# A change to a kernel

A Trainium2 kernel in Tile. Each change is traced through the code before it is run; then its result is given, and at the end why.

## The inputs

From the reference program:

~~~python
kernel_name = 'mk_xattn_ffn_d1_seqx_r4_11aa29'
~~~

The reference program's inputs, by name, type and shape:

~~~text
x: float32 [8, 512, 256]
ctx_2048: float32 [8, 512, 512]
mask_BxS2_fk1: float32 [8, 512]
L0_xattn_W_src: float32 [512, 512]
L0_xattn_b_src: float32 [512]
L0_xattn_W_tgt: float32 [256, 256]
L0_xattn_b_tgt: float32 [256]
L0_xattn_W_out: float32 [256, 512]
L0_xattn_b_out: float32 [256]
L0_ffn_gate_w: float32 [16, 256]
L0_ffn_w_gate: float32 [16, 256, 128]
L0_ffn_w_up: float32 [16, 256, 128]
L0_ffn_w_down: float32 [16, 128, 256]
L0_ffn_sw_gate: float32 [256, 128]
L0_ffn_sw_up: float32 [256, 128]
L0_ffn_sw_down: float32 [128, 256]
~~~

## The kernel

This version passes the check below.

~~~python
import math
from contextlib import ExitStack
import concourse.bass as bass
import concourse.tile as tile
from concourse import mybir
from concourse.masks import make_identity
from concourse._compat import with_exitstack
F32 = mybir.dt.float32
F32R = mybir.dt.float32r
F16 = mybir.dt.float16
BF16 = mybir.dt.bfloat16
I32 = mybir.dt.int32
AF = mybir.ActivationFunctionType
ALU = mybir.AluOpType
AX = mybir.AxisListType
PSUM = bass.MemoryType.PSUM
DRAM = bass.MemoryType.DRAM
@with_exitstack
def kernel_body(
    ctx: ExitStack,
    tc: tile.TileContext,
    x: bass.AP,
    cx: bass.AP,
    mask: bass.AP,
    W_src: bass.AP,
    b_src: bass.AP,
    W_tgt: bass.AP,
    b_tgt: bass.AP,
    W_out: bass.AP,
    b_out: bass.AP,
    gate_w: bass.AP,
    w_gate: bass.AP,
    w_up: bass.AP,
    w_down: bass.AP,
    sw_gate: bass.AP,
    sw_up: bass.AP,
    sw_down: bass.AP,
    out: bass.AP,
):
    nc = tc.nc
    P = 128
    B, S, D = x.shape
    CS = cx.shape[2]
    NH = 8
    HD = D // NH
    NT = S // P
    KC = CS // P
    E, _, H = w_gate.shape
    NE = E + 1
    TOPK = 8
    SCALE = 1.0 / math.sqrt(HD)
    LSH = 10.0 * math.log(2.0)
    NEG = -1.0e30
    EPS = 1e-5
    NSLOT = 8
    VW = 97
    WN = 1536
    FB = 1
    const = ctx.enter_context(tc.tile_pool(name="const", bufs=1))
    dram = ctx.enter_context(tc.tile_pool(name="dram", bufs=2, space=DRAM))
    small = ctx.enter_context(tc.tile_pool(name="small", bufs=2))
    ident = const.tile([P, P], F32, name="ident")
    make_identity(nc, ident)
    lsh = const.tile([P, 1], F32, name="lsh")
    nc.vector.memset(lsh, LSH)
    def rsqrt(dst, src, n, parts=P):
        half = small.tile([P, 8], F32, tag="rs_h", name="rs_h")[:parts, :n]
        tmp = small.tile([P, 8], F32, tag="rs_t", name="rs_t")[:parts, :n]
        itm = small.tile([P, 8], I32, tag="rs_i", name="rs_i")[:parts, :n]
        nc.vector.tensor_scalar(half, src, -0.5, None, ALU.mult)
        nc.vector.tensor_scalar(itm, src.bitcast(I32), 1, None, ALU.logical_shift_right)
        nc.vector.tensor_scalar(dst.bitcast(I32), itm, -1, 0x5F3759DF, ALU.mult, ALU.add)
        for _ in range(3):
            nc.vector.tensor_tensor(tmp, dst, dst, ALU.mult)
            nc.vector.tensor_tensor(tmp, tmp, half, ALU.mult)
            nc.vector.scalar_tensor_tensor(dst, tmp, 1.5, dst, ALU.add, ALU.mult)
    def ln_stats(xb):
        st = small.tile([P, NT, 6], F32, tag="ln_st", name="ln_st")
        mv = small.tile([P, NT, 2], F32, tag="ln_mv", name="ln_mv")
        ve = small.tile([P, NT], F32, tag="ln_ve", name="ln_ve")
        rs = small.tile([P, NT], F32, tag="ln_rs", name="ln_rs")
        for c in range(NT):
            nc.vector.bn_stats(st[:, c, :], xb[:, c, :])
            nc.vector.bn_aggr(mv[:, c, :], st[:, c, :])
        nc.vector.tensor_scalar(ve, mv[:, :, 1], EPS, None, ALU.add)
        rsqrt(rs, ve, NT)
        return mv, rs
    def split(hi, lo, src, hi_eng="act", lo_eng="dve"):
        if hi_eng == "act":
            nc.scalar.copy(hi, src)
        elif hi_eng == "dve":
            nc.vector.tensor_copy(hi, src)
        else:
            nc.gpsimd.tensor_scalar(hi, src, 1.0, None, ALU.mult)
        eng = nc.vector if lo_eng == "dve" else nc.gpsimd
        eng.tensor_tensor(lo, src, hi.bitcast(F32), ALU.subtract)
    def mm3(ps, lh, ll, rh, rl, start, stop):
        nc.tensor.matmul(ps, ll, rh, start=start, stop=False)
        nc.tensor.matmul(ps, lh, rl, start=False, stop=False)
        nc.tensor.matmul(ps, lh, rh, start=False, stop=stop)
    gwh = const.tile([P, 2, E], F32R, name="gwh")
    gwl = const.tile([P, 2, E], F32R, name="gwl")
    wpool = ctx.enter_context(tc.tile_pool(name="wpool", bufs=1))
    ap = ctx.enter_context(tc.tile_pool(name="ap", bufs=1))
    psS = ctx.enter_context(tc.tile_pool(name="psS", bufs=2, space=PSUM))
    pso = ctx.enter_context(tc.tile_pool(name="pso", bufs=1, space=PSUM))
    psm = ctx.enter_context(tc.tile_pool(name="psm", bufs=1, space=PSUM))
    psy = ctx.enter_context(tc.tile_pool(name="psy", bufs=1, space=PSUM))
    psg = ctx.enter_context(tc.tile_pool(name="psgu", bufs=1, space=PSUM))
    def misc(name):
        return psm.tile([P, 512], F32, tag="misc", name=name)
    def row(name, dt=F32, parts=P):
        return ap.tile([P, S], dt, tag="row", name=name, bufs=4)[:parts, :]
    def stage(name):
        return ap.tile([P, S], F32R, tag="stage", name=name, bufs=4)
    def n4(name):
        return ap.tile([P, NT, D], F32, tag="n4", name=name, bufs=2)
    xt = {}
    cxt = {}
    def load_x(b):
        xt[b] = ap.tile([P, NT, D], F32, tag="x", name=f"x{b}", bufs=3)
        nc.sync.dma_start(xt[b], x[b].rearrange("(c p) d -> p c d", p=P))
    def load_ctx(b):
        t = []
        for g in range(2):
            th = ap.tile([P, 2, CS], F32, tag="cx", name=f"cx{b}{g}", bufs=2)
            nc.sync.dma_start(th, cx[b, g * 256 : (g + 1) * 256, :].rearrange("(c p) f -> p c f", p=P))
            t += [th[:, 0, :], th[:, 1, :]]
        cxt[b] = t
    wsh = wpool.tile([P, KC, 2 * D], F32R, name="wsh")
    wsl = wpool.tile([P, KC, 2 * D], F32R, name="wsl")
    wth = wpool.tile([P, 2, D], F32R, name="wth")
    wtl = wpool.tile([P, 2, D], F32R, name="wtl")
    woh = wpool.tile([P, 4, D], F32R, name="woh")
    wol = wpool.tile([P, 4, D], F32R, name="wol")
    bkc = wpool.tile([P, 2], F32, name="bkc")
    bvc = wpool.tile([P, 2], F32, name="bvc")
    bqc = wpool.tile([P, 2], F32, name="bqc")
    bob = wpool.tile([P, D], F32, name="bob")
    mrow = dram.tile([B, S], F32, name="mrow", bufs=1)
    wdr = dram.tile([NE, P, WN], F32, name="wdr", bufs=1)
    load_x(0)
    load_ctx(0)
    wt_n = ap.tile([P, 2, D], F32, tag="x", name="wt_n", bufs=3)
    nc.sync.dma_start(wt_n, W_tgt.rearrange("(c p) f -> p c f", p=P))
    ws_n = []
    for g in range(2):
        t = n4(f"ws_n{g}").rearrange("p c d -> p (c d)").rearrange("p (c f) -> p c f", c=2)
        nc.sync.dma_start(t, W_src[g * 256 : (g + 1) * 256, :].rearrange("(c p) f -> p c f", p=P))
        ws_n += [t[:, 0, :], t[:, 1, :]]
    wo_n = ap.tile([P, 2, 2 * D], F32, tag="x", name="wo_n", bufs=3)
    nc.sync.dma_start(wo_n, W_out.rearrange("(c p) f -> p c f", p=P))
    with nc.allow_non_contiguous_dma("bias columns"):
        nc.sync.dma_start(bkc, b_src[0:D].rearrange("(c p) -> p c", p=P))
        nc.sync.dma_start(bvc, b_src[D : 2 * D].rearrange("(c p) -> p c", p=P))
        nc.sync.dma_start(bqc, b_tgt.rearrange("(c p) -> p c", p=P))
    nc.sync.dma_start(bob, b_out.unsqueeze(0).to_broadcast([P, D]))
    m8 = row("m8", parts=B)
    nc.sync.dma_start(m8, mask)
    nc.vector.tensor_scalar(m8, m8, 0.0, NEG, ALU.is_equal, ALU.mult)
    nc.sync.dma_start(mrow, m8)
    gw_n = row("gw_n", parts=E)[:, :D]
    nc.sync.dma_start(gw_n, gate_w)
    kst = [ap.tile([99, S], F32R, name=f"kst{i}") for i in range(NSLOT)]
    qst = [ap.tile([99, S], F32R, name=f"qst{i}") for i in range(NSLOT)]
    for i in range(NSLOT):
        nc.gpsimd.memset(kst[i][96:99, :].bitcast(F32), 1.0)
        nc.gpsimd.memset(qst[i][96:99, :].bitcast(F32), 1.0)
    v3s = [ap.tile([P, NT, NH, VW], BF16, name=f"v3_{i}") for i in range(2)]
    for i in range(2):
        nc.gpsimd.memset(v3s[i][:, :, :, HD : HD + 1], 1.0)
    def transposed(name, ins, n):
        ps = misc(name)
        for i, a in enumerate(ins):
            nc.tensor.transpose(ps[:, i * P : (i + 1) * P], a, ident)
        return ps[:, :n]
    for ic in range(2):
        ps = transposed(f"wtT{ic}", [wt_n[:, oc, ic * P : (ic + 1) * P] for oc in range(2)], D)
        split(wth[:, ic, :], wtl[:, ic, :], ps)
    for ic in range(KC):
        ps = transposed(f"wsT{ic}", [ws_n[oc][:, ic * P : (ic + 1) * P] for oc in range(4)], 2 * D)
        split(wsh[:, ic, :], wsl[:, ic, :], ps)
    for ic in range(4):
        ps = transposed(f"woT{ic}", [wo_n[:, oc, ic * P : (ic + 1) * P] for oc in range(2)], D)
        split(woh[:, ic, :], wol[:, ic, :], ps)
    onesf = row("onesf")[:, :P]
    nc.vector.memset(onesf, 1.0)
    bvf = row("bvf")[:, :D]
    bvh = stage("bvh")[:, :D]
    bvl = stage("bvl")[:, :D]
    for c in range(2):
        nc.vector.tensor_scalar(bvf[:, c * P : (c + 1) * P], onesf, bvc[:, c : c + 1], None, ALU.mult)
    split(bvh, bvl, bvf)
    psb = misc("psb")
    for c in range(2):
        mm3(psb[:, :D], bvh[:, c * P : (c + 1) * P], bvl[:, c * P : (c + 1) * P], woh[:, 2 + c, :], wol[:, 2 + c, :], c == 0, c == 1)
    nc.vector.tensor_tensor(bob, psb[:, :D], bob, ALU.add)
    gsq = row("gsq", parts=E)[:, :D]
    gss = small.tile([E, 1], F32, name="gss")
    grs = small.tile([E, 1], F32, name="grs")
    nc.vector.tensor_tensor(gsq, gw_n, gw_n, ALU.mult)
    nc.vector.tensor_reduce(gss, gsq, AX.X, ALU.add)
    nc.vector.tensor_scalar(gss, gss, 1e-24, None, ALU.max)
    rsqrt(grs, gss, 1, E)
    nc.vector.tensor_scalar(gw_n, gw_n, grs, None, ALU.mult)
    psgw = misc("psgw")
    for c in range(2):
        nc.tensor.transpose(psgw[:, c * E : (c + 1) * E], gw_n[:, c * P : (c + 1) * P], ident[:E, :E])
    split(gwh.rearrange("p c e -> p (c e)"), gwl.rearrange("p c e -> p (c e)"), psgw[:, : 2 * E])
    def prep_w(e):
        sg, su, sd = (w_gate[e], w_up[e], w_down[e]) if e < E else (sw_gate, sw_up, sw_down)
        raw = row(f"raw{e}")
        r4 = raw.rearrange("p (k j h) -> p k j h", k=2, j=2)
        rawd = row(f"rawd{e}")[:, :D]
        nc.sync.dma_start(r4[:, :, 0, :], sg.rearrange("(k p) h -> p k h", p=P))
        nc.sync.dma_start(r4[:, :, 1, :], su.rearrange("(k p) h -> p k h", p=P))
        nc.sync.dma_start(rawd, sd)
        w = wtile(f"wp{e}")
        split(w[:, 0:512], w[:, 512:1024], raw)
        split(w[:, 1024:1280], w[:, 1280:1536], rawd)
        nc.sync.dma_start(wdr[e], w.bitcast(F32))
    def wtile(name):
        return ap.tile([P, WN], F32R, tag="w", name=name, bufs=3)
    st = {}
    def prep_x(b):
        xb = xt[b]
        mv, rs = ln_stats(xb)
        xn = n4(f"xn{b}")
        for c in range(NT):
            nc.vector.tensor_scalar(xn[:, c, :], xb[:, c, :], mv[:, c, 0:1], rs[:, c : c + 1], ALU.subtract, ALU.mult)
        xh = ap.tile([P, 2, S], F32R, tag="xh", name=f"xh{b}")
        xl = ap.tile([P, 2, S], F32R, tag="xl", name=f"xl{b}")
        for k in range(2):
            ps = transposed(f"xT{b}{k}", [xn[:, c, k * P : (k + 1) * P] for c in range(NT)], S)
            split(xh[:, k, :], xl[:, k, :], ps)
        for c in range(NT):
            nc.gpsimd.tensor_tensor(xb[:, c, :], xb[:, c, :], bob, ALU.add)
        st[b] = {"xh": xh, "xl": xl}
    def prep_ctx(b):
        t = cxt[b]
        ch = ap.tile([P, KC, S], F32R, tag="ch", name=f"ch{b}")
        cl = ap.tile([P, KC, S], F32R, tag="cl", name=f"cl{b}")
        for c in range(NT):
            ps = transposed(f"cT{b}{c}", [t[c][:, k * P : (k + 1) * P] for k in range(KC)], S)
            p3 = ps.rearrange("p (k s) -> p k s", k=KC)
            split(ch[:, :, c * P : (c + 1) * P], cl[:, :, c * P : (c + 1) * P], p3)
        st[b]["ch"], st[b]["cl"] = ch, cl
    def slot(b, h):
        return (b * NH + h) % NSLOT
    def proj_q(b, m):
        s = st[b]
        mb = row(f"mb{b}{m}")
        nc.sync.dma_start(mb, mask[b : b + 1, :].to_broadcast([P, S]))
        ps = misc(f"q{b}{m}")
        for k in range(2):
            mm3(ps, wth[:, k, m * P : (m + 1) * P], wtl[:, k, m * P : (m + 1) * P], s["xh"][:, k, :], s["xl"][:, k, :], k == 0, k == 1)
        nc.vector.scalar_tensor_tensor(mb, ps, bqc[:, m : m + 1], mb, ALU.add, ALU.mult)
        qh = stage(f"qh{b}{m}")
        ql = stage(f"ql{b}{m}")
        split(qh, ql, mb, "act", "pool")
        for j in range(4):
            sl = slot(b, 4 * m + j)
            r = slice(j * HD, (j + 1) * HD)
            nc.sync.dma_start(qst[sl][0:32, :].bitcast(F32), qh[r, :].bitcast(F32))
            nc.sync.dma_start(qst[sl][32:64, :].bitcast(F32), qh[r, :].bitcast(F32))
            nc.sync.dma_start(qst[sl][64:96, :].bitcast(F32), ql[r, :].bitcast(F32))
    def proj_k(b, m):
        s = st[b]
        ps = misc(f"k{b}{m}")
        for k in range(KC):
            mm3(ps, wsh[:, k, m * P : (m + 1) * P], wsl[:, k, m * P : (m + 1) * P], s["ch"][:, k, :], s["cl"][:, k, :], k == 0, k == KC - 1)
        kh = stage(f"kh{b}{m}")
        kl = stage(f"kl{b}{m}")
        nc.scalar.activation(kh, ps, AF.Identity, bias=bkc[:, m : m + 1])
        nc.vector.scalar_tensor_tensor(kl, ps, bkc[:, m : m + 1], kh.bitcast(F32), ALU.add, ALU.subtract)
        for j in range(4):
            sl = slot(b, 4 * m + j)
            r = slice(j * HD, (j + 1) * HD)
            nc.sync.dma_start(kst[sl][0:32, :].bitcast(F32), kh[r, :].bitcast(F32))
            nc.sync.dma_start(kst[sl][32:64, :].bitcast(F32), kl[r, :].bitcast(F32))
            nc.sync.dma_start(kst[sl][64:96, :].bitcast(F32), kh[r, :].bitcast(F32))
            nc.sync.dma_start(kst[sl][96:97, :].bitcast(F32), mrow[b : b + 1, :])
    def proj_v(b, g):
        s = st[b]
        ps = misc(f"v{b}{g}")
        for i in range(2):
            c = 2 * g + i
            for k in range(KC):
                mm3(ps[:, i * D : (i + 1) * D], s["ch"][:, k, c * P : (c + 1) * P], s["cl"][:, k, c * P : (c + 1) * P], wsh[:, k, D : 2 * D], wsl[:, k, D : 2 * D], k == 0, k == KC - 1)
        v3 = v3s[b % 2]
        pv = ps.rearrange("p (i h d) -> p i h d", i=2, h=NH)
        cs = slice(2 * g, 2 * g + 2)
        b1 = v3[:, cs, :, 0:HD]
        b2 = v3[:, cs, :, HD + 1 : 2 * HD + 1]
        b3 = v3[:, cs, :, 2 * HD + 1 : 3 * HD + 1]
        r1 = row(f"vr{b}{g}").rearrange("p (i h d) -> p i h d", i=2, h=NH)
        nc.scalar.copy(b1, pv)
        nc.vector.tensor_tensor(r1, pv, b1, ALU.subtract)
        nc.vector.tensor_copy(b2, r1)
        nc.gpsimd.tensor_tensor(b3, r1, b2, ALU.subtract)
    def out_proj(b, nm, lh, ll, wk):
        xb = xt[b]
        for g in range(2):
            ps = misc(f"{nm}{b}{g}")
            for i in range(2):
                c = 2 * g + i
                for k in range(2):
                    mm3(ps[:, i * D : (i + 1) * D], lh[k][:, c * P : (c + 1) * P], ll[k][:, c * P : (c + 1) * P], woh[:, wk + k, :], wol[:, wk + k, :], k == 0, k == 1)
            xg = xb[:, 2 * g : 2 * g + 2, :].rearrange("p c d -> p (c d)")
            nc.vector.tensor_tensor(xg, ps, xg, ALU.add)
    def xpart(b):
        s = st[b]
        out_proj(b, "xo", [s["xh"][:, k, :] for k in range(2)], [s["xl"][:, k, :] for k in range(2)], 0)
    def scores_max(b, h):
        sl = slot(b, h)
        if h % 4 == 0:
            st[b][f"nm{h // 4}"] = small.tile([P, NT, 4], F32, tag="nm", name=f"nm{b}{h}")
        nm = st[b][f"nm{h // 4}"]
        for c in range(NT):
            ps = psS.tile([P, S], F32, tag="s", name=f"s1_{b}{h}{c}")
            nc.tensor.matmul(ps, qst[sl][0:97, c * P : (c + 1) * P], kst[sl][0:97, :], start=True, stop=True)
            nc.vector.tensor_reduce(nm[:, c, h % 4 : h % 4 + 1], ps, AX.X, ALU.max, negate=True)
    def max_rows(b, g):
        nm = st[b][f"nm{g}"]
        mx = small.tile([P, NT, 4, 2], F32R, tag="mx", name=f"mx{b}{g}")
        nc.vector.tensor_copy(mx[:, :, :, 0], nm)
        nc.vector.tensor_tensor(mx[:, :, :, 1], nm, mx[:, :, :, 0].bitcast(F32), ALU.subtract)
        ps = misc(f"mT{b}{g}")
        for c in range(NT):
            nc.tensor.transpose(ps[:8, c * P : (c + 1) * P], mx[:, c].rearrange("p h j -> p (h j)").bitcast(F32), ident)
        mt = row(f"mt{b}{g}", F32, 8)
        nc.scalar.copy(mt.bitcast(F32R), ps[:8, :])
        for j in range(4):
            nc.sync.dma_start(qst[slot(b, 4 * g + j)][97:99, :].bitcast(F32), mt[2 * j : 2 * j + 2, :])
    def probs(b, h):
        sl = slot(b, h)
        P4 = []
        for c in range(NT):
            ps = psS.tile([P, S], F32, tag="s", name=f"s2_{b}{h}{c}")
            nc.tensor.matmul(ps, kst[sl][0:99, c * P : (c + 1) * P], qst[sl][0:99, :], start=True, stop=True)
            p32 = row(f"p32_{b}{h}{c}")
            ph = ap.tile([P, S], F16, tag="ph", name=f"ph_{b}{h}{c}", bufs=6)
            pl = ap.tile([P, S], F16, tag="pl", name=f"pl_{b}{h}{c}", bufs=6)
            nc.scalar.activation(p32, ps, AF.Exp, bias=lsh, scale=SCALE)
            nc.scalar.activation(ph, ps, AF.Exp, bias=lsh, scale=SCALE)
            nc.gpsimd.tensor_tensor(pl, p32, ph, ALU.subtract)
            P4.append((ph, pl))
        return P4
    def attend(b, h, P4):
        s = st[b]
        v3 = v3s[b % 2]
        if h == 0:
            s["on"] = n4(f"on{b}")
        on = s["on"]
        po = pso.tile([P, NT, P], F32, tag="o", name=f"o{b}{h}")
        for k, (ph, pl) in enumerate(P4):
            for c in range(NT):
                nc.tensor.matmul(po[:, c, 0:VW], ph[:, c * P : (c + 1) * P], v3[:, k, h, :], start=(k == 0 and c == 0), stop=False, skip_group_check=True)
                nc.tensor.matmul(po[:, c, 0 : 2 * HD + 1], pl[:, c * P : (c + 1) * P], v3[:, k, h, 0 : 2 * HD + 1], start=False, stop=(k == NT - 1), skip_group_check=True)
        oc = ap.tile([P, NT, VW], F32, tag="oc", name=f"oc{b}{h}", bufs=2)
        nc.scalar.copy(oc, po[:, :, 0:VW])
        r = small.tile([P, NT, 1], F32, tag="orc", name=f"orc{b}{h}")
        nc.vector.reciprocal(r, oc[:, :, HD : HD + 1])
        t = ap.tile([P, NT, HD], F32, tag="ot", name=f"ot{b}{h}", bufs=2)
        nc.vector.tensor_tensor(t, oc[:, :, HD + 1 : 2 * HD + 1], oc[:, :, 2 * HD + 1 : VW], ALU.add)
        nc.vector.tensor_tensor(t, t, oc[:, :, 0:HD], ALU.add)
        nc.vector.tensor_tensor(on[:, :, h * HD : (h + 1) * HD], t, r.to_broadcast([P, NT, HD]), ALU.mult)
    def finish(b):
        on = st[b]["on"]
        oh, ol = [], []
        for k in range(2):
            ps = transposed(f"oT{b}{k}", [on[:, c, k * P : (k + 1) * P] for c in range(NT)], S)
            oh.append(stage(f"oh{b}{k}"))
            ol.append(stage(f"ol{b}{k}"))
            split(oh[k], ol[k], ps)
        out_proj(b, "oo", oh, ol, 2)
    fs = {}
    def ffn_prep(b):
        xb = xt[b]
        mv, rs = ln_stats(xb)
        xf = n4(f"xf{b}")
        for c in range(NT):
            nc.vector.tensor_scalar(xf[:, c, :], xb[:, c, :], mv[:, c, 0:1], rs[:, c : c + 1], ALU.subtract, ALU.mult)
        fh = ap.tile([P, 2, S], F32R, tag="fh", name=f"fh{b}", bufs=FB)
        fl = ap.tile([P, 2, S], F32R, tag="fl", name=f"fl{b}", bufs=FB)
        for k in range(2):
            ps = transposed(f"fT{b}{k}", [xf[:, c, k * P : (k + 1) * P] for c in range(NT)], S)
            split(fh[:, k, :], fl[:, k, :], ps)
        ss = small.tile([P, NT], F32, tag="ss", name=f"ss{b}")
        rn = small.tile([P, NT], F32, tag="rn", name=f"rn{b}")
        nc.vector.tensor_tensor(ss, rs, rs, ALU.mult)
        nc.vector.scalar_tensor_tensor(ss, ss, float(D), mv[:, :, 1], ALU.mult, ALU.mult)
        nc.vector.tensor_scalar(ss, ss, 1e-24, None, ALU.max)
        rsqrt(rn, ss, NT)
        lg = misc(f"lg{b}")[:, : NT * E].rearrange("p (c e) -> p c e", c=NT)
        for c in range(NT):
            for k in range(2):
                mm3(lg[:, c, :], fh[:, k, c * P : (c + 1) * P], fl[:, k, c * P : (c + 1) * P], gwh[:, k, :], gwl[:, k, :], k == 0, k == 1)
        sc = small.tile([P, NT, E], F32, tag="sc", name=f"sc{b}")
        nc.vector.tensor_tensor(sc, lg, rn.unsqueeze(2).to_broadcast([P, NT, E]), ALU.mult)
        nc.scalar.activation(sc, sc, AF.Tanh, scale=0.5)
        nc.vector.tensor_scalar(sc, sc, 0.5, 0.5, ALU.mult, ALU.add)
        t8 = small.tile([P, NT, TOPK], F32, tag="t8", name=f"t8{b}")
        rep = small.tile([P, NT, E], F32, tag="rep", name=f"rep{b}")
        for c in range(NT):
            nc.vector.max(t8[:, c, :], sc[:, c, :])
            nc.vector.match_replace(rep[:, c, :], t8[:, c, :], sc[:, c, :], 0.0)
        sm = small.tile([P, NT], F32, tag="sm", name=f"sm{b}")
        nc.vector.tensor_reduce(sm, t8, AX.X, ALU.add)
        nc.vector.tensor_scalar(sm, sm, 2.0, None, ALU.mult)
        nc.vector.reciprocal(sm, sm)
        nc.vector.tensor_tensor(sc, sc, rep, ALU.subtract)
        nc.vector.tensor_tensor(sc, sc, sm.unsqueeze(2).to_broadcast([P, NT, E]), ALU.mult)
        pc = misc(f"gT{b}")
        for c in range(NT):
            nc.tensor.transpose(pc[:E, c * P : (c + 1) * P], sc[:, c, :], ident)
        ct = row(f"ct{b}", parts=E)
        nc.scalar.copy(ct, pc[:E, :])
        cd = dram.tile([E, S], F32, tag="cd", name=f"cd{b}")
        nc.sync.dma_start(cd, ct)
        fs[b] = [fh, fl, cd, None, None]
    def up(b, e):
        fh, fl, cd = fs[b][:3]
        w = wtile(f"w{b}_{e}")
        nc.sync.dma_start(w.bitcast(F32), wdr[e])
        if e < E:
            cb = ap.tile([P, S], F32, tag="cb", name=f"cb{b}_{e}", bufs=3)
            nc.sync.dma_start(cb, cd[e : e + 1, :].to_broadcast([P, S]))
        g = psg.tile([P, S], F32, tag="g", name=f"g{b}_{e}")
        u = psg.tile([P, S], F32, tag="u", name=f"u{b}_{e}")
        for j, ps in ((0, g), (1, u)):
            for k in range(2):
                o = (2 * k + j) * H
                mm3(ps, w[:, o : o + H], w[:, 512 + o : 512 + o + H], fh[:, k, :], fl[:, k, :], k == 0, k == 1)
        a = ap.tile([P, S], F32, tag="act", name=f"act{b}_{e}", bufs=3)
        nc.scalar.activation(a, g, AF.Tanh, scale=0.5)
        nc.vector.scalar_tensor_tensor(a, a, 1.0, g, ALU.add, ALU.mult)
        if e < E:
            nc.gpsimd.tensor_tensor(a, a, cb, ALU.mult)
            nc.vector.tensor_tensor(a, u, a, ALU.mult)
        else:
            nc.vector.scalar_tensor_tensor(a, a, 0.5, u, ALU.mult, ALU.mult)
        hh = ap.tile([P, S], F32R, tag="hh", name=f"hh{b}_{e}", bufs=2)
        hl = ap.tile([P, S], F32R, tag="hl", name=f"hl{b}_{e}", bufs=2)
        split(hh, hl, a, "act", "dve")
        return w, hh, hl
    def down(b, e, w, hh, hl):
        y = fs[b][3]
        for c in range(NT):
            cs = slice(c * P, (c + 1) * P)
            o = y[:, c, :]
            nc.tensor.matmul(o, hl[:, cs], w[:, 1024:1280], start=(e == 0 and c % 2 == 0), stop=False, skip_group_check=True)
            nc.tensor.matmul(o, hh[:, cs], w[:, 1280:1536], start=False, stop=False, skip_group_check=True)
            nc.tensor.matmul(o, hh[:, cs], w[:, 1024:1280], start=False, stop=(e == NE - 1), skip_group_check=True)
    def expert(b, e):
        f = fs[b]
        if e == 0:
            f[3] = psy.tile([P, NT, D], F32, tag="y", name=f"y{b}")
        cur = (b, e, *up(b, e))
        if f[4] is not None:
            down(*f[4])
        f[4] = cur
        if e == NE - 1:
            down(*cur)
            xb = xt[b]
            for c in range(0, NT, 2):
                nc.vector.tensor_tensor(xb[:, c : c + 2, :], f[3][:, c : c + 2, :], xb[:, c : c + 2, :], ALU.add)
            nc.sync.dma_start(out[b].rearrange("(c p) d -> p c d", p=P), xb)
    units = [(b, e) for b in range(B) for e in range(NE)]
    done = [0]
    def experts(n, last):
        for _ in range(n):
            if done[0] < len(units) and units[done[0]][0] <= last:
                expert(*units[done[0]])
                done[0] += 1
    prep_x(0)
    prep_ctx(0)
    proj_q(0, 0)
    proj_k(0, 0)
    proj_v(0, 0)
    proj_v(0, 1)
    load_x(1)
    load_ctx(1)
    xpart(0)
    for h in range(4):
        scores_max(0, h)
    max_rows(0, 0)
    pend = None
    we = 0
    for b in range(B):
        nb = b + 1 < B
        for h in range(NH):
            if h == 0:
                proj_q(b, 1)
                proj_k(b, 1)
            cur = (b, h, probs(b, h))
            if pend is not None:
                attend(*pend)
            pend = cur
            if h == 0:
                if b > 0:
                    finish(b - 1)
                    if b > 1:
                        experts(NE, b - 2)
                    ffn_prep(b - 1)
            elif h == 1:
                scores_max(b, 4)
                scores_max(b, 5)
            elif h == 2:
                scores_max(b, 6)
                scores_max(b, 7)
                max_rows(b, 1)
            if nb:
                if h == 2:
                    st[b + 1] = {}
                    prep_x(b + 1)
                elif h == 3:
                    prep_ctx(b + 1)
                    if b + 2 < B:
                        load_x(b + 2)
                        load_ctx(b + 2)
                elif h == 4:
                    proj_q(b + 1, 0)
                    proj_k(b + 1, 0)
                elif h == 5:
                    proj_v(b + 1, 0)
                    scores_max(b + 1, 0)
                    scores_max(b + 1, 1)
                elif h == 6:
                    scores_max(b + 1, 2)
                    scores_max(b + 1, 3)
                    max_rows(b + 1, 0)
                    proj_v(b + 1, 1)
                elif h == 7:
                    xpart(b + 1)
            if b == 0:
                for _ in range(3 if h == 0 else 2):
                    if we < NE:
                        prep_w(we)
                        we += 1
            else:
                experts(3 if h == 1 else 2, b - 1)
    attend(*pend)
    finish(B - 1)
    experts(NE, B - 2)
    ffn_prep(B - 1)
    experts(NE, B - 1)
_INS = ['x', 'ctx_2048', 'mask_BxS2_fk1', 'L0_xattn_W_src', 'L0_xattn_b_src', 'L0_xattn_W_tgt', 'L0_xattn_b_tgt', 'L0_xattn_W_out', 'L0_xattn_b_out', 'L0_ffn_gate_w', 'L0_ffn_w_gate', 'L0_ffn_w_up', 'L0_ffn_w_down', 'L0_ffn_sw_gate', 'L0_ffn_sw_up', 'L0_ffn_sw_down']
_OUTS = [((8, 512, 256), 'float32')]
def kernel(**inputs):
    import numpy as _np
    import concourse.bacc as _bacc
    import concourse.tile as _tile
    from concourse import mybir as _mybir
    from concourse.bass_utils import run_bass_kernel_spmd as _run
    nc = _bacc.Bacc("TRN2", target_bir_lowering=False, num_devices=1)
    arrays, args = {}, []
    for name in _INS:
        a = _np.ascontiguousarray(inputs[name])
        if a.dtype.kind in "iu":
            a = a.astype(_np.int64)
        arrays[f"in_{name}_dram"] = a
        args.append(nc.dram_tensor(f"in_{name}_dram", a.shape, _mybir.dt.from_np(a.dtype), kind="ExternalInput").ap())
    for i, (shape, dtype) in enumerate(_OUTS):
        dt = _mybir.dt.from_np(_np.dtype(dtype))
        args.append(nc.dram_tensor(f"out_{i}_dram", shape, dt, kind="ExternalOutput").ap())
    with _tile.TileContext(nc) as tc:
        kernel_body(tc, *args)
    r = _run(nc, [arrays], core_ids=[0])
    got = tuple(r.results[0][f"out_{i}_dram"] for i in range(len(_OUTS)))
    return got[0]
~~~

## The check

Each version is built for the chip and then run in the instruction-level simulator with its race detector on. The run must end, and the outputs must be finite and agree with the reference within bounds. A version can fail by a data race, a semaphore race, a deadlock, NaN or inf, wrong values, a read of memory that it has not written, or a refusal by the build. The simulator fills memory that was never written with NaN and refuses most reads of bytes that still belong to an earlier tile. Tile gives a tile its slot at its first write; tiles of one tag take their slots in the order in which the code first writes them, while other ready work may be reordered; a deadlock over slots is found when the kernel is built. The race detector takes semaphore waits and drains, with what follows from them, as order. Queue order serves between TensorE's matmuls and transposes, except in the row-tile case below; on another engine it does not order a compute instruction's write after an earlier compute instruction's read, whatever the distance. It also counts as data races, when nothing orders them, two engines on one PSUM bank and 32-partition quadrant, reads included; two matmuls from different row tiles of one tiling mode into one bank and quadrant; and two Pool instructions in which different Q7 cores both read or both write the same 16 partitions, the cores being counted from each operand's start partition. A wait on an engine's compute instruction covers its earlier compute instructions. Most reads of SBUF or PSUM bytes last written under another tensor's name are refused, padding included.

## Change 1, to the kernel above

~~~diff
--- before.py
+++ after.py
@@ -52,10 +52,9 @@
     LSH = 10.0 * math.log(2.0)
     NEG = -1.0e30
     EPS = 1e-5
-    NSLOT = 8
     VW = 97
     WN = 1536
-    FB = 1
+    FB = 2
     const = ctx.enter_context(tc.tile_pool(name="const", bufs=1))
     dram = ctx.enter_context(tc.tile_pool(name="dram", bufs=2, space=DRAM))
     small = ctx.enter_context(tc.tile_pool(name="small", bufs=2))
@@ -102,15 +101,13 @@
     gwl = const.tile([P, 2, E], F32R, name="gwl")
     wpool = ctx.enter_context(tc.tile_pool(name="wpool", bufs=1))
     ap = ctx.enter_context(tc.tile_pool(name="ap", bufs=1))
-    psS = ctx.enter_context(tc.tile_pool(name="psS", bufs=2, space=PSUM))
-    pso = ctx.enter_context(tc.tile_pool(name="pso", bufs=1, space=PSUM))
-    psm = ctx.enter_context(tc.tile_pool(name="psm", bufs=1, space=PSUM))
+    psm = ctx.enter_context(tc.tile_pool(name="psm", bufs=4, space=PSUM))
     psy = ctx.enter_context(tc.tile_pool(name="psy", bufs=1, space=PSUM))
     psg = ctx.enter_context(tc.tile_pool(name="psgu", bufs=1, space=PSUM))
     def misc(name):
         return psm.tile([P, 512], F32, tag="misc", name=name)
     def row(name, dt=F32, parts=P):
-        return ap.tile([P, S], dt, tag="row", name=name, bufs=4)[:parts, :]
+        return ap.tile([P, S], dt, tag="row", name=name, bufs=2)[:parts, :]
     def stage(name):
         return ap.tile([P, S], F32R, tag="stage", name=name, bufs=4)
     def n4(name):
@@ -122,10 +119,10 @@
         nc.sync.dma_start(xt[b], x[b].rearrange("(c p) d -> p c d", p=P))
     def load_ctx(b):
         t = []
-        for g in range(2):
-            th = ap.tile([P, 2, CS], F32, tag="cx", name=f"cx{b}{g}", bufs=2)
-            nc.sync.dma_start(th, cx[b, g * 256 : (g + 1) * 256, :].rearrange("(c p) f -> p c f", p=P))
-            t += [th[:, 0, :], th[:, 1, :]]
+        for c in range(NT):
+            th = ap.tile([P, CS], F32, tag="cx", name=f"cx{b}{c}", bufs=2)
+            nc.sync.dma_start(th, cx[b, c * P : (c + 1) * P, :])
+            t.append(th)
         cxt[b] = t
     wsh = wpool.tile([P, KC, 2 * D], F32R, name="wsh")
     wsl = wpool.tile([P, KC, 2 * D], F32R, name="wsl")
@@ -137,7 +134,8 @@
     bvc = wpool.tile([P, 2], F32, name="bvc")
     bqc = wpool.tile([P, 2], F32, name="bqc")
     bob = wpool.tile([P, D], F32, name="bob")
-    mrow = dram.tile([B, S], F32, name="mrow", bufs=1)
+    kscr = dram.tile([2 * B, 67, 4, S], F32, name="kscr", bufs=1)
+    qscr = dram.tile([2 * B, 65, 4, S], F32, name="qscr", bufs=1)
     wdr = dram.tile([NE, P, WN], F32, name="wdr", bufs=1)
     load_x(0)
     load_ctx(0)
@@ -158,17 +156,16 @@
     m8 = row("m8", parts=B)
     nc.sync.dma_start(m8, mask)
     nc.vector.tensor_scalar(m8, m8, 0.0, NEG, ALU.is_equal, ALU.mult)
-    nc.sync.dma_start(mrow, m8)
+    o16 = row("o16", parts=16)
+    nc.gpsimd.memset(o16, 1.0)
+    for g in range(2):
+        nc.sync.dma_start(kscr[:, 64].rearrange("(b g) j s -> b g j s", g=2)[:, g], m8.unsqueeze(1).to_broadcast([B, 4, S]))
+    nc.sync.dma_start(kscr[:, 65:67].rearrange("n r j s -> n (r j) s"), o16.unsqueeze(1).to_broadcast([16, 8, S]))
+    nc.sync.dma_start(qscr[:, 64], o16.unsqueeze(1).to_broadcast([16, 4, S]))
     gw_n = row("gw_n", parts=E)[:, :D]
     nc.sync.dma_start(gw_n, gate_w)
-    kst = [ap.tile([99, S], F32R, name=f"kst{i}") for i in range(NSLOT)]
-    qst = [ap.tile([99, S], F32R, name=f"qst{i}") for i in range(NSLOT)]
-    for i in range(NSLOT):
-        nc.gpsimd.memset(kst[i][96:99, :].bitcast(F32), 1.0)
-        nc.gpsimd.memset(qst[i][96:99, :].bitcast(F32), 1.0)
-    v3s = [ap.tile([P, NT, NH, VW], BF16, name=f"v3_{i}") for i in range(2)]
-    for i in range(2):
-        nc.gpsimd.memset(v3s[i][:, :, :, HD : HD + 1], 1.0)
+    v3 = ap.tile([P, NT, NH, VW], BF16, name="v3")
+    nc.gpsimd.memset(v3[:, :, :, HD : HD + 1], 1.0)
     def transposed(name, ins, n):
         ps = misc(name)
         for i, a in enumerate(ins):
@@ -183,9 +180,9 @@
     for ic in range(4):
         ps = transposed(f"woT{ic}", [wo_n[:, oc, ic * P : (ic + 1) * P] for oc in range(2)], D)
         split(woh[:, ic, :], wol[:, ic, :], ps)
-    onesf = row("onesf")[:, :P]
+    onesf = ap.tile([P, S], F32, tag="p32", name="onesf", bufs=3)[:, :P]
     nc.vector.memset(onesf, 1.0)
-    bvf = row("bvf")[:, :D]
+    bvf = ap.tile([P, S], F32, tag="p32", name="bvf", bufs=3)[:, :D]
     bvh = stage("bvh")[:, :D]
     bvl = stage("bvl")[:, :D]
     for c in range(2):
@@ -209,7 +206,7 @@
     split(gwh.rearrange("p c e -> p (c e)"), gwl.rearrange("p c e -> p (c e)"), psgw[:, : 2 * E])
     def prep_w(e):
         sg, su, sd = (w_gate[e], w_up[e], w_down[e]) if e < E else (sw_gate, sw_up, sw_down)
-        raw = row(f"raw{e}")
+        raw = ap.tile([P, S], F32, tag="p32", name=f"raw{e}", bufs=3)
         r4 = raw.rearrange("p (k j h) -> p k j h", k=2, j=2)
         rawd = row(f"rawd{e}")[:, :D]
         nc.sync.dma_start(r4[:, :, 0, :], sg.rearrange("(k p) h -> p k h", p=P))
@@ -245,8 +242,9 @@
             p3 = ps.rearrange("p (k s) -> p k s", k=KC)
             split(ch[:, :, c * P : (c + 1) * P], cl[:, :, c * P : (c + 1) * P], p3)
         st[b]["ch"], st[b]["cl"] = ch, cl
-    def slot(b, h):
-        return (b * NH + h) % NSLOT
+    def stack(b, h):
+        q, k = st[b][f"stk{h // 4}"]
+        return q[:, h % 4, :], k[:, h % 4, :]
     def proj_q(b, m):
         s = st[b]
         mb = row(f"mb{b}{m}")
@@ -258,12 +256,13 @@
         qh = stage(f"qh{b}{m}")
         ql = stage(f"ql{b}{m}")
         split(qh, ql, mb, "act", "pool")
-        for j in range(4):
-            sl = slot(b, 4 * m + j)
-            r = slice(j * HD, (j + 1) * HD)
-            nc.sync.dma_start(qst[sl][0:32, :].bitcast(F32), qh[r, :].bitcast(F32))
-            nc.sync.dma_start(qst[sl][32:64, :].bitcast(F32), qh[r, :].bitcast(F32))
-            nc.sync.dma_start(qst[sl][64:96, :].bitcast(F32), ql[r, :].bitcast(F32))
+        n = 2 * b + m
+        nc.sync.dma_start(qscr[n, 0:32].rearrange("r j s -> j r s"), qh.bitcast(F32))
+        nc.sync.dma_start(qscr[n, 32:64].rearrange("r j s -> j r s"), ql.bitcast(F32))
+        t = ap.tile([99, 4, S], F32R, tag="qst", name=f"qst{b}{m}", bufs=2)
+        nc.sync.dma_start(t[0:32].bitcast(F32), qscr[n, 0:32])
+        nc.sync.dma_start(t[32:97].bitcast(F32), qscr[n])
+        s[f"q{m}"] = t
     def proj_k(b, m):
         s = st[b]
         ps = misc(f"k{b}{m}")
@@ -273,13 +272,13 @@
         kl = stage(f"kl{b}{m}")
         nc.scalar.activation(kh, ps, AF.Identity, bias=bkc[:, m : m + 1])
         nc.vector.scalar_tensor_tensor(kl, ps, bkc[:, m : m + 1], kh.bitcast(F32), ALU.add, ALU.subtract)
-        for j in range(4):
-            sl = slot(b, 4 * m + j)
-            r = slice(j * HD, (j + 1) * HD)
-            nc.sync.dma_start(kst[sl][0:32, :].bitcast(F32), kh[r, :].bitcast(F32))
-            nc.sync.dma_start(kst[sl][32:64, :].bitcast(F32), kl[r, :].bitcast(F32))
-            nc.sync.dma_start(kst[sl][64:96, :].bitcast(F32), kh[r, :].bitcast(F32))
-            nc.sync.dma_start(kst[sl][96:97, :].bitcast(F32), mrow[b : b + 1, :])
+        n = 2 * b + m
+        nc.sync.dma_start(kscr[n, 32:64].rearrange("r j s -> j r s"), kh.bitcast(F32))
+        nc.sync.dma_start(kscr[n, 0:32].rearrange("r j s -> j r s"), kl.bitcast(F32))
+        t = ap.tile([99, 4, S], F32R, tag="kst", name=f"kst{b}{m}", bufs=2)
+        nc.sync.dma_start(t[0:32].bitcast(F32), kscr[n, 32:64])
+        nc.sync.dma_start(t[32:99].bitcast(F32), kscr[n])
+        s[f"stk{m}"] = (s[f"q{m}"], t)
     def proj_v(b, g):
         s = st[b]
         ps = misc(f"v{b}{g}")
@@ -287,7 +286,6 @@
             c = 2 * g + i
             for k in range(KC):
                 mm3(ps[:, i * D : (i + 1) * D], s["ch"][:, k, c * P : (c + 1) * P], s["cl"][:, k, c * P : (c + 1) * P], wsh[:, k, D : 2 * D], wsl[:, k, D : 2 * D], k == 0, k == KC - 1)
-        v3 = v3s[b % 2]
         pv = ps.rearrange("p (i h d) -> p i h d", i=2, h=NH)
         cs = slice(2 * g, 2 * g + 2)
         b1 = v3[:, cs, :, 0:HD]
@@ -312,33 +310,34 @@
         s = st[b]
         out_proj(b, "xo", [s["xh"][:, k, :] for k in range(2)], [s["xl"][:, k, :] for k in range(2)], 0)
     def scores_max(b, h):
-        sl = slot(b, h)
+        qs, ks = stack(b, h)
         if h % 4 == 0:
             st[b][f"nm{h // 4}"] = small.tile([P, NT, 4], F32, tag="nm", name=f"nm{b}{h}")
         nm = st[b][f"nm{h // 4}"]
         for c in range(NT):
-            ps = psS.tile([P, S], F32, tag="s", name=f"s1_{b}{h}{c}")
-            nc.tensor.matmul(ps, qst[sl][0:97, c * P : (c + 1) * P], kst[sl][0:97, :], start=True, stop=True)
+            ps = psm.tile([P, S], F32, tag="misc", name=f"s1_{b}{h}{c}")
+            nc.tensor.matmul(ps, qs[0:97, c * P : (c + 1) * P], ks[0:97, :], start=True, stop=True)
             nc.vector.tensor_reduce(nm[:, c, h % 4 : h % 4 + 1], ps, AX.X, ALU.max, negate=True)
     def max_rows(b, g):
         nm = st[b][f"nm{g}"]
-        mx = small.tile([P, NT, 4, 2], F32R, tag="mx", name=f"mx{b}{g}")
-        nc.vector.tensor_copy(mx[:, :, :, 0], nm)
-        nc.vector.tensor_tensor(mx[:, :, :, 1], nm, mx[:, :, :, 0].bitcast(F32), ALU.subtract)
+        mx = small.tile([P, NT, 2, 4], F32R, tag="mx", name=f"mx{b}{g}")
+        nc.vector.tensor_copy(mx[:, :, 0, :], nm)
+        nc.vector.tensor_tensor(mx[:, :, 1, :], nm, mx[:, :, 0, :].bitcast(F32), ALU.subtract)
         ps = misc(f"mT{b}{g}")
         for c in range(NT):
-            nc.tensor.transpose(ps[:8, c * P : (c + 1) * P], mx[:, c].rearrange("p h j -> p (h j)").bitcast(F32), ident)
+            nc.tensor.transpose(ps[:8, c * P : (c + 1) * P], mx[:, c].rearrange("p j h -> p (j h)").bitcast(F32), ident)
         mt = row(f"mt{b}{g}", F32, 8)
         nc.scalar.copy(mt.bitcast(F32R), ps[:8, :])
-        for j in range(4):
-            nc.sync.dma_start(qst[slot(b, 4 * g + j)][97:99, :].bitcast(F32), mt[2 * j : 2 * j + 2, :])
+        ms = dram.tile([2, 4, S], F32, tag="ms", name=f"ms{b}{g}")
+        nc.sync.dma_start(ms.rearrange("j h s -> (j h) s"), mt)
+        nc.sync.dma_start(st[b][f"stk{g}"][0][97:99].bitcast(F32), ms)
     def probs(b, h):
-        sl = slot(b, h)
+        qs, ks = stack(b, h)
         P4 = []
         for c in range(NT):
-            ps = psS.tile([P, S], F32, tag="s", name=f"s2_{b}{h}{c}")
-            nc.tensor.matmul(ps, kst[sl][0:99, c * P : (c + 1) * P], qst[sl][0:99, :], start=True, stop=True)
-            p32 = row(f"p32_{b}{h}{c}")
+            ps = psm.tile([P, S], F32, tag="misc", name=f"s2_{b}{h}{c}")
+            nc.tensor.matmul(ps, ks[0:99, c * P : (c + 1) * P], qs[0:99, :], start=True, stop=True)
+            p32 = ap.tile([P, S], F32, tag="p32", name=f"p32_{b}{h}{c}", bufs=3)
             ph = ap.tile([P, S], F16, tag="ph", name=f"ph_{b}{h}{c}", bufs=6)
             pl = ap.tile([P, S], F16, tag="pl", name=f"pl_{b}{h}{c}", bufs=6)
             nc.scalar.activation(p32, ps, AF.Exp, bias=lsh, scale=SCALE)
@@ -348,11 +347,10 @@
         return P4
     def attend(b, h, P4):
         s = st[b]
-        v3 = v3s[b % 2]
         if h == 0:
             s["on"] = n4(f"on{b}")
         on = s["on"]
-        po = pso.tile([P, NT, P], F32, tag="o", name=f"o{b}{h}")
+        po = psm.tile([P, NT, P], F32, tag="misc", name=f"o{b}{h}")
         for k, (ph, pl) in enumerate(P4):
             for c in range(NT):
                 nc.tensor.matmul(po[:, c, 0:VW], ph[:, c * P : (c + 1) * P], v3[:, k, h, :], start=(k == 0 and c == 0), stop=False, skip_group_check=True)
@@ -392,10 +390,14 @@
         nc.vector.scalar_tensor_tensor(ss, ss, float(D), mv[:, :, 1], ALU.mult, ALU.mult)
         nc.vector.tensor_scalar(ss, ss, 1e-24, None, ALU.max)
         rsqrt(rn, ss, NT)
+        lt = misc(f"lt{b}")
+        for k in range(2):
+            mm3(lt[:E, :], gwh[:, k, :], gwl[:, k, :], fh[:, k, :], fl[:, k, :], k == 0, k == 1)
+        ls = row(f"ls{b}", parts=E)
+        nc.scalar.copy(ls, lt[:E, :])
         lg = misc(f"lg{b}")[:, : NT * E].rearrange("p (c e) -> p c e", c=NT)
         for c in range(NT):
-            for k in range(2):
-                mm3(lg[:, c, :], fh[:, k, c * P : (c + 1) * P], fl[:, k, c * P : (c + 1) * P], gwh[:, k, :], gwl[:, k, :], k == 0, k == 1)
+            nc.tensor.transpose(lg[:, c, :], ls[:, c * P : (c + 1) * P], ident[:E, :E])
         sc = small.tile([P, NT, E], F32, tag="sc", name=f"sc{b}")
         nc.vector.tensor_tensor(sc, lg, rn.unsqueeze(2).to_broadcast([P, NT, E]), ALU.mult)
         nc.scalar.activation(sc, sc, AF.Tanh, scale=0.5)
@@ -432,7 +434,7 @@
             for k in range(2):
                 o = (2 * k + j) * H
                 mm3(ps, w[:, o : o + H], w[:, 512 + o : 512 + o + H], fh[:, k, :], fl[:, k, :], k == 0, k == 1)
-        a = ap.tile([P, S], F32, tag="act", name=f"act{b}_{e}", bufs=3)
+        a = ap.tile([P, S], F32, tag="act", name=f"act{b}_{e}", bufs=2)
         nc.scalar.activation(a, g, AF.Tanh, scale=0.5)
         nc.vector.scalar_tensor_tensor(a, a, 1.0, g, ALU.add, ALU.mult)
         if e < E:
@@ -477,9 +479,6 @@
     prep_ctx(0)
     proj_q(0, 0)
     proj_k(0, 0)
-    proj_v(0, 0)
-    proj_v(0, 1)
-    load_x(1)
     load_ctx(1)
     xpart(0)
     for h in range(4):
@@ -490,18 +489,18 @@
     for b in range(B):
         nb = b + 1 < B
         for h in range(NH):
-            if h == 0:
-                proj_q(b, 1)
-                proj_k(b, 1)
             cur = (b, h, probs(b, h))
             if pend is not None:
                 attend(*pend)
             pend = cur
             if h == 0:
+                proj_v(b, 0)
+                proj_v(b, 1)
+                proj_q(b, 1)
+                proj_k(b, 1)
+            if h == 0:
                 if b > 0:
                     finish(b - 1)
-                    if b > 1:
-                        experts(NE, b - 2)
                     ffn_prep(b - 1)
             elif h == 1:
                 scores_max(b, 4)
@@ -517,20 +516,17 @@
                 elif h == 3:
                     prep_ctx(b + 1)
                     if b + 2 < B:
-                        load_x(b + 2)
                         load_ctx(b + 2)
                 elif h == 4:
                     proj_q(b + 1, 0)
                     proj_k(b + 1, 0)
                 elif h == 5:
-                    proj_v(b + 1, 0)
                     scores_max(b + 1, 0)
                     scores_max(b + 1, 1)
                 elif h == 6:
                     scores_max(b + 1, 2)
                     scores_max(b + 1, 3)
                     max_rows(b + 1, 0)
-                    proj_v(b + 1, 1)
                 elif h == 7:
                     xpart(b + 1)
             if b == 0:
@@ -539,7 +535,9 @@
                         prep_w(we)
                         we += 1
             else:
-                experts(3 if h == 1 else 2, b - 1)
+                experts(3 if h == 1 else 2, b - 1 if h > 0 else b - 2)
+            if h == 0 and nb:
+                load_x(b + 1)
     attend(*pend)
     finish(B - 1)
     experts(NE, B - 2)
~~~

### Trace

1. Hunks in order.
- Constants: `NSLOT` removed, `FB = 2` for tags `fh` and `fl`.
- PSUM: `psS` and `pso` removed, `psm` at `bufs=4`, tag `misc`. Tag `row` goes from 4 to 2.
- `load_ctx`: four `[P, CS]` tiles in two `cx` slots.
- DRAM: `mrow` removed; `kscr` `[16, 67, 4, 512]` and `qscr` `[16, 65, 4, 512]` added, with fills from `m8` and a new `o16`.
- The sixteen `kst`/`qst` tiles and the second `v3` are removed. `onesf`, `bvf`, `raw` and the `p32` tiles use tag `p32`, 3 slots.
- `proj_q`/`proj_k` go through DRAM into `[99, 4, S]` tiles, tags `qst` and `kst`, 2 slots each.
- `max_rows`: layout (j, h), through DRAM tile `ms`.
- `ffn_prep`: logits formed as `[E, S]`, copied, then transposed. `act` goes from 3 to 2.
- Schedule: `proj_v`, `proj_q(b,1)`, `proj_k(b,1)` move after `attend` at h=0; `load_x(b+1)` goes to the end of h=0; the full drain `experts(NE, b - 2)` at h=0 goes.

2. Space. PSUM: `misc` 4 banks, `y` `[P, 4, 256]` fp32 2 banks, `g` and `u` 1 each: 8 of 8. SBUF per partition relative to the passing version: `row` -4096, `cx` -4096, second `v3` -6208, `act` -2048, `p32` +6144, `fh`/`fl` +8192. The stacks stay equal: 16 x 2048 = 32768 against 4 x 8192. Net is -2112 bytes, so SBUF use falls and the build has room.

3. Contents of the stacks. q: `t[0:32]` gets `qscr[n, 0:32]` = qh. `t[32:97]` gets all 65 rows: 32:64 qh, 64:96 ql, 96 ones from `o16`. k: `t[0:32]` gets `kscr[n, 32:64]` = kh; `t[32:99]` gives 32:64 kl, 64:96 kh, 96 the mask, 97:99 ones. The row products are qh·kh, qh·kl, ql·kh, 1·mask and max·1, the former sum. Rows q 97:99 come from `max_rows` before `probs`; `scores_max` reads only `0:97`. Every read row has a writer.

4. Are the constant rows indexed properly? `kscr[:, 64]` viewed `(b g)` with g=2 puts batch b at n = 2b+g, which matches `n = 2 * b + m`. `kscr[:, 65:67]` as `n (r j) s` is `[16, 8, 512]` against a broadcast of `[16, 512]`; r and j merge because r steps 4·S. `qscr[:, 64]` is `[16, 4, 512]`. With B=8, 2B = 16, so all n are covered.

5. Head scatter: `dma_start(qscr[n, 0:32].rearrange("r j s -> j r s"), qh.bitcast(F32))`. The destination is `[4, 32, 512]`, the source `[128, 512]`; 65536 elements each. Row j·32+r of the source meets (j, r), the right head. Would the builder refuse different ranks? No printed line shows it. The Trainium skill's DMA page warns of an SBUF side whose non-leading dim steps partitions, which mis-addresses; here the SBUF side as written has dim 0 over 128 partitions, and the permutation lies on the DRAM side, where that rule does not apply. It remains a residual risk of refusal.

6. `max_rows`: `mx` is `[P, NT, 2, 4]`; after the transpose, row j·4+h. `ms` `(j h)` keeps it, and `[97:99]` receives `[2, 4, S]`: row 97+j, head h. The old layout is consistently replaced.

7. Does sharing `misc` deadlock with `ph` at 6 slots? At h=1, the four `ph` of h=0 are live. `ph` c0 and c1 take slots 5 and 6; c2 waits for `attend(0,0)`. The `s2` tiles c2 and c3 then hold two `misc` slots, and `po` is next in tag order. Two of four remain once c0 and c1 are read, so `po` is written, its k=0 matmuls free the first `ph`, and c2 proceeds. `p32` c2 and c3 need two of three slots, and `attend` needs none of them. No cycle.

8. `cx`: cx02 waits for cx00's transposes in `prep_ctx(0)`, which in `misc` order follow wtT, wsT, woT. Those need `wt_n`, `ws_n`, `wo_n`, coded after cx02's DMA but under other tags, so that ready work may go ahead. Then cT00 frees cx00. `load_ctx(1)` is after `prep_ctx(0)`, cx12 waits for `prep_ctx(1)` at b=0, h=3, and `load_ctx(2)` follows it. Closed by tag order.

9. `row` at two: m8, o16 and gw_n; gw_n takes m8's slot after the two mask DMAs, and gsq takes o16's, or the other way round. Later mb, vr, rawd, mt, ls and ct each have a short life, and ls and ct are at most a pair. `stage` at 4: finish needs four (oh and ol for k = 0, 1); the earlier qh, ql, kh, kl are freed by their scratch DMAs. `n4`: on(b-1) is read by finish before xf(b-1), and on(b) comes next; two suffice.

10. `qst`: qst(b+1,0) at h=4 takes the slot of qst(b,0), last read in `probs(b,3)`, coded before. qst(b+1,1), at b+1 h=0, takes qst(b,1), last read in `probs(b,7)`. `kst` is the same. `ch`(b): `proj_v` and `proj_k(b,1)` at h=0, overwritten at h=3. `xh`: `proj_q(b,1)` at h=0, overwritten at h=2.

11. Single `v3`: at b=1, h=0 the code has `attend(0,7)`, then `proj_v(1,·)`, and `attend(1,0)` only at h=1. Old values are read before the overwrite, and the new ones are ready. Column `HD` keeps its ones, as b1, b2, b3 cover 0:32, 33:65, 65:97.

12. Experts. In b=0 prep_w runs up to 3+14 = 17 times. At b=1, h=0 `last` is -1: none. h=1..7 give 3+12 = 15. At b=2, h=0 two more with last=0 reach 17, enough for an E of 16 (E is set by the inputs); then out[0] frees x0. `load_x(3)`, coded after, takes x0's slot. x1 and x2 take those of `wt_n` and `wo_n`. `ffn_prep(1)` comes before the last two experts of batch 0, so fh0 and fh1 coexist: `FB = 2`, and `cd` has 2. After b=7, `experts(NE, 6)` ends batch 6.

13. Router: lhsT gwh `[P, E]`, rhs `fh[:, k, :]` give `lt[:E, :]`; the three products are the same with operands exchanged. `ls[:, c*P:(c+1)*P]` `[E, 128]` with `ident[:E, :E]` gives `[128, E]`. All four transposes sit at row 0 and write disjoint columns; since the Trainium skill's PSUM page ties lost data only to open accumulation, a cleared bit does no harm.

14. Forecast. No certain fault is found. The riskiest access is the scatter of step 5, closed for contents by `"r j s -> j r s"` matching partition j·32+r, with a refusal over the differing ranks left possible; next is a slot cycle in the shared `misc`, closed in step 7 by `bufs=4`. A pass is expected.

Verdict before the run: it passes the check (chance of passing: 79 in 100).

### Result

The version passed the check.

## Why change 1 passed

A near version deadlocked:

~~~text
DeadlockException: Deadlock detected!
Tile cx02_106 (needed by I-107, InstDMACopy from kernel.py::124) is waiting for a slot of tag 'cx' of pool 'ap' (bufs=2); all of that tag's slots are held by cx00_102, cx01_104.
Tile bvf_195 (needed by I-198, InstTensorScalarPtr from kernel.py::189) is waiting for a slot of tag 'row' of pool 'ap' (bufs=2); all of that tag's slots are held by gw_n_131, onesf_193.
Tile x3_3703 (needed by I-3704, InstDMACopy from kernel.py::119) is waiting for a slot of tag 'x' of pool 'ap' (bufs=3); all of that tag's slots are held by x0_100, x1_625, x2_1909.
[cut]
~~~

From that version to this one:

~~~diff
--- before.py
+++ after.py
@@ -181,7 +181,7 @@
         ps = transposed(f"woT{ic}", [wo_n[:, oc, ic * P : (ic + 1) * P] for oc in range(2)], D)
         split(woh[:, ic, :], wol[:, ic, :], ps)
-    onesf = row("onesf")[:, :P]
+    onesf = ap.tile([P, S], F32, tag="p32", name="onesf", bufs=3)[:, :P]
     nc.vector.memset(onesf, 1.0)
-    bvf = row("bvf")[:, :D]
+    bvf = ap.tile([P, S], F32, tag="p32", name="bvf", bufs=3)[:, :D]
     bvh = stage("bvh")[:, :D]
     bvl = stage("bvl")[:, :D]
@@ -207,5 +207,5 @@
     def prep_w(e):
         sg, su, sd = (w_gate[e], w_up[e], w_down[e]) if e < E else (sw_gate, sw_up, sw_down)
-        raw = row(f"raw{e}")
+        raw = ap.tile([P, S], F32, tag="p32", name=f"raw{e}", bufs=3)
         r4 = raw.rearrange("p (k j h) -> p k j h", k=2, j=2)
         rawd = row(f"rawd{e}")[:, :D]
~~~

The place most easily broken is tag `row`, which this change cuts to `bufs=2`. `gw_n` is loaded early and last read by the `psgw` transposes, coded after `gsq`, another `row` tile. Here the tag's opening order is `m8`, `o16`, `gw_n`, `gsq`: `gw_n` and `gsq` take the slots that `m8` and `o16` leave, and nothing stands between `gw_n` and `gsq`. The lines that keep this are `onesf = ap.tile([P, S], F32, tag="p32", name="onesf", bufs=3)` and the matching one for `bvf`: two tiles in three slots.

The near version had both in `row`. Its message says `bvf_195` waits while `gw_n_131` and `onesf_193` hold both slots. `onesf` is freed only once `bvf` has been written from it; `gw_n` only after `gsq`, which follows `bvf` in the tag's order. Neither can go first.

The deciding rule, first writes of one tag in code order, comes from the check's description. The stalls of `cx02_106` and `x3_3703` are likely consequences: `cT00` follows `psb` in tag `misc`, and `psb` needs `bvf`.

The original kernel also kept `onesf` and `bvf` in `row`; `bufs=4` protected it, enough for `gw_n`, `onesf`, `bvf` and `gsq` together. The build and simulator pass show nothing about the chip.

The trace in hindsight. The forecast was right. Step 9 decided it: gw_n and gsq do take the slots that m8 and o16 leave, gsq only because `onesf` and `bvf` left `row`, which step 1 records and step 9 does not say. Step 8 lists wtT, wsT and woT before `cT00` but omits `psb` and `psgw`, the link through which the near version likely stalled `cx`. Step 14 ranked the head scatter as riskiest and passed over `row`. The pass settles step 5's doubt: the builder took the differing ranks and the values agreed. Step 12 assumed an E of 16, which the printed input list gives: `L0_ffn_w_gate` is [16, 256, 128]. Recounted: -2112 bytes, 8 PSUM banks, 17 `prep_w` calls and 15 experts in b=1 stand.

To carry over. When a change lowers a tag's `bufs`, list that tag's first writes in code order and, for each long-lived tile such as `gw_n`, check that the tiles on which its last read depends, by data or by the tag's order, can pass through the remaining slots; a tile computed from another of the same tag needs both at once.
